# A change to a kernel

A Trainium2 kernel in raw Bass. Each change is traced through the code before it is run; then its result is given, and at the end why.

## The inputs

The reference program's inputs, by name, type and shape:

~~~text
L0_attn_x: float32 [4, 1024, 128]
L0_attn_ln_gamma: float32 [128]
L0_attn_ln_beta: float32 [128]
L0_attn_w_qkv: float32 [128, 3072]
L0_attn_w_out: float32 [1024, 128]
L0_attn_b_out: float32 [128]
L0_ffn_w_gate: float32 [352, 128]
L0_ffn_w_up: float32 [352, 128]
L0_ffn_w_down: float32 [128, 352]
~~~

## The kernel

This version passes the check below. Parts that the changes do not touch are left out, as marked.

~~~python
import itertools
from contextlib import ExitStack
import numpy as np
import concourse.bass as bass
from concourse import mybir
F32 = mybir.dt.float32
F32R = mybir.dt.float32r
I32 = mybir.dt.int32
ALU = mybir.AluOpType
ACT = mybir.ActivationFunctionType
AX = mybir.AxisListType
PART = 128
BATCH, TOKENS, D = 4, 1024, 128
HEADS, HD = 16, 64
INNER = HEADS * HD
FFN = 352
BLOCK = 16
EPS = 1e-5
SCALE = HD ** -0.5
TILES = BATCH * TOKENS // PART
# ... lines 21 to 24 left out
CH = 512
RING = 8
STEPS = 2 * JT
HALF = TPB // 2
SETS = 3
FIRST_KEYS = 2
QUARTER = CH // 2
KSL = [(0, 128), (128, 128), (256, FFN - 256)]
GT = 4
GROUPS = TILES // GT
# ... lines 35 to 38 left out
def wait(engine, semaphore, value):
    if value > 0:
        engine.wait_ge(semaphore, value)
def each(scale, blocks):
    return scale[:, 0:blocks].unsqueeze(2).broadcast_to([PART, blocks, BLOCK])
def block_program(nc, ctx, x_d, gamma_d, beta_d, wqkv_d, wout_d, bout_d, wg_d, wu_d, wd_d,
                  cos_d, sin_d, ident_d, sums_d, recips_d, out_d):
    def sb(name, shape, dt=F32):
        return ctx.enter_context(nc.sbuf_tensor(name, shape, dt))
    def sem(name):
        return ctx.enter_context(nc.semaphore(name))
# ... lines 50 to 53 left out
    ident = sb("ident", [PART, PART])
# ... lines 55 to 78 left out
    ln_columns = sb("ln_columns", [PART, 13 * TILES])
    y_amax = sb("y_amax", [PART, 2, CH // BLOCK])
    y_recip = sb("y_recip", [PART, 2, CH // BLOCK])
    y_exp = sb("y_exp", [PART, CH])
    y_scale = sb("y_scale", [PART, 2, CH // BLOCK])
    h_scale = sb("h_scale", [PART, 2, GT * FFN // BLOCK])
    amax = sb("amax", [PART, 96])
    qrecip = sb("qrecip", [PART, 96])
    qscale = sb("qscale", [PART, 96])
    wgT = sb("wgT", [PART, FFN])
    wuT = sb("wuT", [PART, FFN])
    wdT = sb("wdT", [PART, 3, D])
    flat = "p a n -> p (a n)"
    probs_flat = probs[:, :].rearrange("p r a n -> p (r a n)")
    ln_stats = ln_columns[:, 0:6 * TILES].rearrange("p (t s) -> p t s", s=6)
    ln_mean, ln_var, ln_tmp0, ln_tmp1, ln_tmp2, ln_rstd, ln_shift = (
        ln_columns[:, (6 + i) * TILES:(7 + i) * TILES] for i in range(7))
    W_COLS = 6 * D + FFN
    w_raw, w_quant = probs_flat[:, 0:2 * TOKENS], probs_flat[:, 2 * TOKENS:4 * TOKENS]
# ... lines 98 to 105 stand in the diff
    mx = ctx.enter_context(nc.psum_tensor("mx", [PART, 2, CH], F32))
# ... lines 107 to 113 stand in the diff
    const_done, one_rows_done = sem("const_done"), sem("one_rows_done")
    bias_added = sem("bias_added")
    xn_done, xnT_ps, xnT_done = sem("xn_done"), sem("xnT_ps"), sem("xnT_done")
    wq_done, wT_ps, wT_done = sem("wq_done"), sem("wT_ps"), sem("wT_done")
    pair_in, wout_in = [sem("even_pair_in"), sem("odd_pair_in")], sem("wout_in")
    mx_full, mx_free, ms_full, ms_free = (sem(n) for n in ("mx_full", "mx_free", "ms_full", "ms_free"))
    po_copied = sem("po_copied")
    cos_done, swap_in = sem("cos_done"), [sem("swap_k_in"), sem("swap_q_in")]
    rotated, hi_done, lo_done = sem("rotated"), sem("hi_done"), sem("lo_done")
    mask_done, key_part = sem("mask_done"), sem("key_part")
    maxcol_done = sem("maxcol_done")
    st_ps, exp_done, pv_ps, key_sum = sem("st_ps"), sem("exp_done"), sem("pv_ps"), sem("key_sum")
    recip_done, norm_done = sem("recip_done"), sem("norm_done")
    sums_out, sums_in, recips_out, recips_in = (sem(n) for n in ("sums_out", "sums_in", "recips_out", "recips_in"))
    stats_done, roots_begun, seeds_done, rstd_done = (sem(n) for n in ("stats_done", "roots_begun", "seeds_done",
                                                                       "rstd_done"))
    y_normalised, y_max_done, y_scale_done = sem("y_normalised"), sem("y_max_done"), sem("y_scale_done")
    y_recip_done, y_scaled, y_exp_done = sem("y_recip_done"), sem("y_scaled"), sem("y_exp_done")
    w_val_done, y_val_done, yq_done = sem("w_val_done"), sem("y_val_done"), sem("yq_done")
    h_own_done = sem("h_own_done")
    gu_ps, tanh_done, h_done = sem("gu_ps"), sem("tanh_done"), sem("h_done")
    h_val_done, hq_done, hT_ps, hT_done = sem("h_val_done"), sem("hq_done"), sem("hT_ps"), sem("hT_done")
# ... lines 136 to 155 left out
    order += [("Y", GROUPS - 2, 0), ("Y", GROUPS - 1, 0)]
# ... lines 157 to 166 left out
    def over_pairs(pair, after={}):
# ... lines 168 to 171 left out
    def over_groups(group, after={}):
        for g in range(GROUPS):
# ... lines 174 to 180 left out
    def _(sp):
# ... lines 182 to 185 left out
        sp.dma_start(ident[:, :], ident_d).then_inc(ln_in, 16)
        sp.dma_start(gamma[:, :], gamma_d.rearrange("(d a) -> d a", a=1)).then_inc(ln_in, 16)
        sp.dma_start(beta[:, :], beta_d.rearrange("(d a) -> d a", a=1)).then_inc(ln_in, 16)
        wait(sp, const_done, 1)
        for m, w in enumerate((wg_d, wu_d)):
            for c, (k0, kn) in enumerate(KSL):
                sp.dma_start(w_raw[0:kn, (3 * m + c) * D:(3 * m + c + 1) * D],
                             w[k0:k0 + kn, :]).then_inc(ffw_in, 16)
        sp.dma_start(w_raw[:, 6 * D:6 * D + FFN], wd_d).then_inc(ffw_in, 16)
# ... lines 195 to 218 left out
        def return_reciprocals(F, c):
# ... lines 220 to 223 left out
            wait(sp, norm_done, n - 1)
# ... lines 225 to 227 left out
        def pair(P):
            F, L = P - 1, P + 2
# ... lines 230 to 251 left out
        for g in range(GROUPS):
            sp.wait_ge(y_done, g + 1)
            sp.dma_start(out_d[g * GT:(g + 1) * GT, :, :].rearrange("t p d -> p t d"),
                         resid[:, g * GT:(g + 1) * GT, :]).then_inc(stored, 16)
        sp.wait_ge(stored, 16 * GROUPS)
    @block.gpsimd
    def _(pool):
# ... lines 259 to 261 left out
        nc.gpsimd.memset(w_raw[:, :], 0.0).then_inc(const_done, 1)
# ... lines 263 to 266 left out
        def add_step(P, i):
# ... lines 268 to 270 left out
            wait(pool, exp_done, STEPS * P + i + 1)
# ... lines 272 to 281 left out
        def link(ins):
            ins.then_inc(pool_step, 1)
            chain[0] += 1
            pool.wait_ge(pool_step, chain[0])
        def round_and_scale(val, exp, scale, blocks):
            b3 = val.rearrange("p (b k) -> p b k", k=BLOCK)
            link(nc.gpsimd.tensor_tensor(val, val, exp, ALU.add))
            link(nc.gpsimd.tensor_tensor(val, val, exp, ALU.subtract))
            return nc.gpsimd.tensor_tensor(b3, b3, each(scale, blocks),
                                           ALU.mult)
        def round_weights():
            pool.wait_ge(w_val_done, 1)
            round_and_scale(w_quant[:, 0:W_COLS], w_work[:, 0:W_COLS], qscale, W_COLS // BLOCK).then_inc(wq_done, 1)
        def y_scales(g):
            pool.wait_ge(y_max_done, g + 1)
            nc.gpsimd.tensor_scalar(y_scale[:, g % 2], y_amax[:, g % 2], 1.0 / 6.0, 1e-12, ALU.mult, ALU.max)\
              .then_inc(y_scale_done, 1)
        def scale_y(g):
            pool.wait_ge(y_recip_done, g + 1)
            link(nc.gpsimd.tensor_scalar(y_recip[:, g % 2], y_recip[:, g % 2], TIES_DOWN, None, ALU.mult))
            y = y_val[g].rearrange("p (b k) -> p b k", k=BLOCK)
            nc.gpsimd.tensor_tensor(y, y, each(y_recip[:, g % 2], CH // BLOCK), ALU.mult).then_inc(y_scaled, 1)
        def round_y(g):
            pool.wait_ge(y_val_done, g + 1)
# ... lines 306 to 312 stand in the diff
            me, se, mo, so = (ln_stats[:, rows, i] for i in (1, 2, 4, 5))
            link(nc.gpsimd.tensor_tensor(mean, me, mo, ALU.add))
            link(nc.gpsimd.tensor_scalar(mean, mean, 0.5, None, ALU.mult))
            link(nc.gpsimd.tensor_tensor(tmp0, me, mo, ALU.subtract))
            link(nc.gpsimd.tensor_tensor(tmp0, tmp0, tmp0, ALU.mult))
            link(nc.gpsimd.tensor_scalar(tmp0, tmp0, 0.25, None, ALU.mult))
            link(nc.gpsimd.tensor_tensor(var, se, so, ALU.add))
            link(nc.gpsimd.tensor_scalar(var, var, 1.0 / D, None, ALU.mult))
            link(nc.gpsimd.tensor_tensor(var, var, tmp0, ALU.add))
            nc.gpsimd.tensor_scalar(tmp0, var, EPS, None, ALU.add).then_inc(roots_begun, 1)
            pool.wait_ge(roots_begun, root)
        def newton(y, rows, root):
            t, a = ln_tmp0[:, rows], ln_tmp1[:, rows]
            pool.wait_ge(seeds_done, root)
            for _ in range(3):
                link(nc.gpsimd.tensor_tensor(a, y, y, ALU.mult))
                link(nc.gpsimd.tensor_tensor(a, a, t, ALU.mult))
                link(nc.gpsimd.tensor_scalar(a, a, -0.5, 1.5, ALU.mult, ALU.add))
                link(nc.gpsimd.tensor_tensor(y, y, a, ALU.mult))
        def twice(rows, root):
            tmp0, tmp1 = ln_tmp0[:, rows], ln_tmp1[:, rows]
            newton(ln_rstd[:, rows], rows, root - 1)
            link(nc.gpsimd.tensor_tensor(tmp1, ln_rstd[:, rows], ln_rstd[:, rows], ALU.mult))
            link(nc.gpsimd.tensor_tensor(tmp0, tmp1, ln_var[:, rows], ALU.mult))
            nc.gpsimd.tensor_scalar(tmp0, tmp0, EPS, None, ALU.add).then_inc(roots_begun, 1)
            pool.wait_ge(roots_begun, root)
        def shift(rows):
            link(nc.gpsimd.tensor_tensor(ln_shift[:, rows], ln_mean[:, rows], ln_rstd[:, rows], ALU.mult))
            nc.gpsimd.tensor_scalar(ln_shift[:, rows], ln_shift[:, rows], -1.0, None, ALU.mult).then_inc(rstd_done, 1)
        def attention_norm(P, i):
# ... lines 343 to 347 left out
            if (P, i) == (4, 1):
                newton(ln_tmp2[:, rows], rows, 2)
                link(nc.gpsimd.tensor_tensor(ln_rstd[:, rows], ln_rstd[:, rows], ln_tmp2[:, rows], ALU.mult))
# ... lines 351 to 375 left out
        def normalise(F, c):
# ... lines 377 to 379 left out
            nc.gpsimd.tensor_tensor(t, t, rsum[:, bass.ts(c, CH)], ALU.mult).then_inc(norm_done, 1)
# ... lines 381 to 388 left out
        def pair(P):
            F, N, L = P - 1, P + 1, P + 2
# ... lines 391 to 413 left out
        def group(g, q):
            if g < GROUPS - 1:
# ... lines 416 to 421 left out
        def last_scales():
            y_scales(GROUPS - 2)
            y_scales(GROUPS - 1)
        def last_scaled():
            scale_y(GROUPS - 2)
            scale_y(GROUPS - 1)
            round_y(GROUPS - 2)
        over_groups(group, {0: last_variance, 1: last_roots, 2: last_scales, 3: last_scaled, 4: lambda: round_y(GROUPS - 1)})
    @block.scalar
    def _(act):
        act.wait_ge(ln_in, 48)
        for c in range(2):
            act.wait_ge(xnT_ps, c + 1)
            nc.scalar.activation(xnT[:, bass.ts(c, CH)], halves[c], ACT.Identity, bias=beta[:, 0:1],
                                 scale=gamma[:, 0:1]).then_inc(xnT_done, 1)
        def ffn_weights():
            for m, wT in enumerate((wgT, wuT)):
                act.wait_ge(wT_ps, m + 1)
                nc.scalar.activation(wT[:, :], st[1][:, m, 0:FFN], ACT.Copy).then_inc(wT_done, 1)
            act.wait_ge(wT_ps, 3)
            nc.scalar.activation(wdT[:, 0:2, :].rearrange("p c d -> p (c d)"), halves[0][:, 0:2 * D], ACT.Copy)\
              .then_inc(wT_done, 1)
            kn = KSL[2][1]
            nc.scalar.activation(wdT[0:kn, 2, :], halves[0][0:kn, 2 * D:3 * D], ACT.Copy).then_inc(wT_done, 1)
        def normalise_x(b, c):
# ... lines 447 to 451 left out
            for t in range(HALF * c, HALF * c + HALF):
                j = b * TPB + t
                nc.scalar.activation(xn[:, t, :], resid[:, j, :], ACT.Identity, bias=ln_shift[:, j:j + 1],
                                     scale=ln_rstd[:, j:j + 1]).then_inc(xn_done, 1)
        def normalise_y(g):
# ... lines 457 to 459 left out
            for t in range(GT):
                j = g * GT + t
                nc.scalar.activation(y_val[g][:, t * D:(t + 1) * D], resid[:, j, :], ACT.Identity,
                                     bias=ln_shift[:, j:j + 1], scale=ln_rstd[:, j:j + 1]).then_inc(y_normalised, 1)
        def x_evac(b, c):
            filled(act, ("X", b, c))
            nc.scalar.activation(xnT[:, b * TOKENS + c * CH:b * TOKENS + (c + 1) * CH], ms[:, :], ACT.Identity,
                                 bias=beta[:, 0:1], scale=gamma[:, 0:1]).then_inc(ms_free, 1)
        def y_evac(g):
            filled(act, ("Y", g, 0))
            nc.scalar.activation(yT[:, g * CH:(g + 1) * CH], ms[:, :], ACT.Copy).then_inc(ms_free, 1)
        def exp(P, i):
# ... lines 472 to 480 left out
            nc.scalar.activation(probs[:, step_n % RING], st[step_n % 2][:, :], ACT.Exp, scale=SCALE)\
              .then_inc(exp_done, 1)
        def v_evac(N, u):
            filled(act, ("V", N, u))
            wait(act, pv_ps, STEPS * (N - 1))
            nc.scalar.activation(v[:, N % 2, HALF * u:HALF * u + HALF].rearrange("p t d -> p (t d)"), ms[:, :], ACT.Copy)\
              .then_inc(ms_free, 1)
        def sum_copy(F, c):
            filled(act, ("S", F, c))
            wait(act, sums_out, 16 * (2 * F + c - 1))
            nc.scalar.activation(sums[:, c, :], ms[:, 0:QUARTER], ACT.Copy).then_inc(ms_free, 1)
        def po_copy(F, c):
# ... lines 493 to 495 left out
            nc.scalar.activation(oT[:, F % 2, bass.ts(c, CH)], po[:, :], ACT.Copy).then_inc(po_copied, 1)
        def hi(L, s):
            act.wait_ge(rotated, 2 * L + s + 1)
            wait(act, st_ps, STEPS * (L - SETS + 1))
            nc.scalar.activation(heads[:, L % SETS, s, 0], raw[s], ACT.Copy).then_inc(hi_done, 1)
        def pair(P):
            F, L = P - 1, P + 2
            for d in range(JT):
                if present(P):
                    exp(P, 2 * d)
                    exp(P, 2 * d + 1)
                if d == 5 and present(L):
                    hi(L, 0)
                if d == 6 and L == 0:
                    ffn_weights()
                if d == 7 and present(L):
                    hi(L, 1)
                for kind, X, u in units_at(P, d):
                    if kind == "V":
                        v_evac(X, u)
# ... lines 516 to 522 stand in the diff
                    po_copy(P, 0)
                for kind, X, u in units_at(P, d):
                    if kind == "S":
                        sum_copy(X, u)
                    if kind == "X":
                        x_evac(X, u)
                    if kind == "Y":
                        y_evac(X)
                if P % PPB == 5 and P < PAIRS - PPB and d in (0, 2):
# ... lines 532 to 565 stand in the diff
        chain = [0]
        def link(ins):
            ins.then_inc(step, 1)
            chain[0] += 1
            dve.wait_ge(step, chain[0])
        def rsqrt(y, t, a):
            link(nc.vector.tensor_scalar(y.bitcast(I32), t.bitcast(I32), 1, None, ALU.logical_shift_right))
            link(nc.vector.tensor_scalar(y.bitcast(I32), y.bitcast(I32), -1.0, float(RSQRT_SEED),
                                         ALU.mult, ALU.add))
            for _ in range(3):
                link(nc.vector.scalar_tensor_tensor(a, y, -0.5, y, ALU.mult, ALU.mult))
                link(nc.vector.tensor_tensor(a, a, t, ALU.mult))
                link(nc.vector.scalar_tensor_tensor(y, a, 1.5, y, ALU.add, ALU.mult))
        def half_statistics(b, half):
            for t in range(b * TPB + HALF * half, b * TPB + HALF * half + HALF):
                nc.vector.bn_stats(ln_stats[:, t, :], resid[:, t, :]).then_inc(stats_done, 1)
        def tile_statistics(b):
            for half in range(2):
                half_statistics(b, half)
        def columns(b):
            return (m[:, b * TPB:(b + 1) * TPB] for m in (ln_mean, ln_var, ln_tmp0, ln_tmp1, ln_tmp2, ln_rstd))
        def variance(b):
            mean, var, tmp0, tmp1, tmp2, rstd = columns(b)
            me, se, mo, so = (ln_stats[:, b * TPB:(b + 1) * TPB, i] for i in (1, 2, 4, 5))
            link(nc.vector.tensor_tensor(mean, me, mo, ALU.add))
            link(nc.vector.tensor_scalar(mean, mean, 0.5, None, ALU.mult))
            link(nc.vector.tensor_tensor(tmp0, me, mo, ALU.subtract))
            link(nc.vector.scalar_tensor_tensor(tmp0, tmp0, 0.25, tmp0, ALU.mult, ALU.mult))
            link(nc.vector.tensor_tensor(var, se, so, ALU.add))
            link(nc.vector.scalar_tensor_tensor(var, var, 1.0 / D, tmp0, ALU.mult, ALU.add))
            link(nc.vector.tensor_scalar(tmp0, var, EPS, None, ALU.add))
        def first_root(b):
            mean, var, tmp0, tmp1, tmp2, rstd = columns(b)
            rsqrt(rstd, tmp0, tmp1)
        def second_root(b):
            mean, var, tmp0, tmp1, tmp2, rstd = columns(b)
            link(nc.vector.tensor_tensor(tmp1, rstd, rstd, ALU.mult))
            link(nc.vector.tensor_tensor(tmp0, tmp1, var, ALU.mult))
            link(nc.vector.tensor_scalar(tmp0, tmp0, EPS, None, ALU.add))
            rsqrt(tmp2, tmp0, tmp1)
# ... lines 606 to 619 stand in the diff
            link(nc.vector.tensor_tensor(val, val, exp, ALU.add))
            link(nc.vector.tensor_tensor(val, val, exp, ALU.subtract))
            return nc.vector.tensor_tensor(blocked(val), blocked(val), each(scale, blocks),
                                           ALU.mult)
        def rounding_constants(exp):
            return nc.vector.tensor_scalar(exp, exp, 1.0, ROUND_C, ALU.max, ALU.mult)
        def normalise_first():
            for t in range(TPB):
                nc.vector.tensor_scalar(xn[:, t, :], resid[:, t, :], ln_mean[:, t:t + 1], ln_rstd[:, t:t + 1],
                                        ALU.subtract, ALU.mult).then_inc(xn_done, 1)
        dve.wait_ge(x_in[0], 16)
        tile_statistics(0)
        dve.wait_ge(stats_done, TPB)
        variance(0)
        first_root(0)
        second_root(0)
        normalise_first()
        dve.wait_ge(ln_in, 48)
        nc.vector.tensor_tensor(mask[:, :], ident[:, 0:HALF], ident[:, HD:HD + HALF], ALU.add).then_inc(mask_done, 1)
# ... lines 639 to 646 stand in the diff
            t, half = u // 2, u % 2
            dve.wait_ge(mx_full, 16 * N + u + 1)
            banks = (mx, st[0], st[1])[u % 3] if N == 0 and u < 12 else mx
            nc.vector.tensor_reduce(negmax[:, t // HALF, :, t % HALF, half], banks[:, :], AX.X, ALU.max, negate=True)\
              .then_inc(mx_free, 1)
        def max_columns(N, c):
            dve.wait_ge(mx_free, 16 * N + 8 * c + 8)
            nc.vector.tensor_reduce(maxcol[:, c].rearrange("p (a k) -> p a k", a=2)[:, :, 0:HALF], negmax[:, c], AX.X,
                                    ALU.min).then_inc(maxcol_done, 1)
        def spread_maxima(N, c):
            filled(dve, ("B", N, c))
            if N > 0:
                dve.wait_ge(st_ps, STEPS * (N - 1) + JT * (c + 1))
            tiles = [PART, HALF, PART]
            nc.vector.tensor_tensor(max_rows[:, bass.ts(c, CH)].rearrange("p (t q) -> p t q", t=HALF),
                                    ms[:, 0:PART].unsqueeze(1).broadcast_to(tiles),
                                    mask[:, :].unsqueeze(2).broadcast_to(tiles), ALU.mult).then_inc(ms_free, 1)
        def first_keys(P, c, a):
            dve.wait_ge(exp_done, STEPS * P + JT * c + FIRST_KEYS)
# ... lines 666 to 669 left out
        def rope_parts(L, u):
# ... lines 671 to 674 left out
            wait(dve, lo_done, 2 * (L - 1) + s + 1)
            wait(dve, swap_in[s], 64 * L)
            nc.vector.tensor_tensor(raw[s][:, part], ms[:, :], cos[:, part], ALU.mult).then_inc(cos_done, 1)
            nc.vector.tensor_tensor(sin_part[:, s, part], ms[:, :], sin[:, part], ALU.mult).then_inc(ms_free, 1)
        def reciprocals(F, c):
            dve.wait_ge(sums_in, 16 * (2 * F + c) + 16)
            nc.vector.reciprocal(spread[:, c, :], spread[:, c, :]).then_inc(recip_done, 1)
        def accumulate(F, u):
# ... lines 683 to 689 left out
            nc.vector.tensor_tensor(t, ms[:, :], t, ALU.add).then_inc(ms_free, 1)
        def pair(P):
            F = P - 1
            for d in range(JT):
# ... lines 694 to 708 left out
                if d == 3 and present(F) and present(P):
                    reciprocals(F, 1)
                if d == 7 and present(P):
                    reciprocals(P, 0)
# ... lines 713 to 748 left out
        def seed(y, rows):
            y = y[:, rows].bitcast(I32)
            nc.vector.tensor_scalar(y, y, -1.0, float(RSQRT_SEED), ALU.mult, ALU.add).then_inc(seeds_done, 1)
        def maxima_y(g):
            dve.wait_ge(y_normalised, GT * (g + 1))
            if g >= 2:
                dve.wait_ge(y_scale_done, g - 1)
            nc.vector.tensor_reduce(y_amax[:, g % 2], blocked(y_val[g]), AX.X, ALU.max, apply_absolute_value=True)\
              .then_inc(y_max_done, 1)
        def reciprocals_y(g):
            dve.wait_ge(y_scale_done, g + 1)
            if g >= 2:
                dve.wait_ge(y_scaled, g - 1)
            nc.vector.reciprocal(y_recip[:, g % 2], y_scale[:, g % 2]).then_inc(y_recip_done, 1)
        def exponents_y(g):
            dve.wait_ge(y_scaled, g + 1)
            wait(dve, yq_done, g)
            exponents(y_val[g], y_exp[:, :]).then_inc(y_exp_done, 1)
        def constants_y(g):
            dve.wait_ge(y_exp_done, g + 1)
            rounding_constants(y_exp[:, :]).then_inc(y_val_done, 1)
        quantise_weights()
        over_pairs(pair)
# ... lines 772 to 783 stand in the diff
                wait(dve, tanh_done, GT * g + t + 1)
                link(nc.vector.scalar_tensor_tensor(h, e, 1.0, gate[:, 0:FFN], ALU.add, ALU.mult))
                nc.vector.scalar_tensor_tensor(h, h, 0.5, up[:, 0:FFN], ALU.mult, ALU.mult).then_inc(h_done, 1)
            if g < 2:
                accumulate(PAIRS - 1, g)
                read_out(dve, ("O", PAIRS - 1, g))
                half_statistics(BATCH - 1, g)
            if g == 0:
                reciprocals(PAIRS - 1, 1)
                filled(dve, ("S", PAIRS - 1, 1))
            if g == 2:
                seed_shift(ln_rstd, batch_rows(BATCH - 1), BATCH + 2)
                seed(ln_rstd, batch_rows(BATCH - 1))
            if g in (3, 4):
                for last in range(GROUPS - 2, GROUPS):
                    (maxima_y, reciprocals_y)[g - 3](last)
# ... lines 800 to 813 stand in the diff
        def add_residual(g):
            wait(dve, down_ps, g + 1)
            t = resid[:, g * GT:(g + 1) * GT, :]
# ... lines 817 to 824 stand in the diff
        pe.wait_ge(ln_in, 48)
        pe.wait_ge(const_done, 1)
        pe.wait_ge(one_rows_done, 2)
        for c in range(2):
            pe.wait_ge(xn_done, HALF * c + HALF)
            for t in range(HALF):
                last = nc.tensor.transpose(halves[c][:, bass.ts(t, PART)], xn[:, HALF * c + t, :], ident[:, :])
            last.then_inc(xnT_ps, 1)
        def ffn_weights():
            pe.wait_ge(wq_done, 1)
            pe.wait_ge(xnT_done, 2)
            for m in range(2):
                for c, (k0, kn) in enumerate(KSL):
                    last = nc.tensor.transpose(st[1][:, m, k0:k0 + kn], w_quant[0:kn, (3 * m + c) * D:(3 * m + c + 1) * D],
                                               ident[0:kn, 0:kn])
                last.then_inc(wT_ps, 1)
            for c, (k0, kn) in enumerate(KSL):
                last = nc.tensor.transpose(halves[0][0:kn, c * D:(c + 1) * D], w_quant[:, 6 * D + k0:6 * D + k0 + kn],
                                           ident[:, :])
            last.then_inc(wT_ps, 1)
        def bank(unit):
            wait(pe, ms_free, order_of[unit])
        def scores(P, i):
# ... lines 848 to 854 left out
            wait(pe, exp_done, step_n - 1)
# ... lines 856 to 859 left out
            for n, (stationary, moving) in enumerate(terms):
                for a in range(2):
                    rows = slice(HD * a, HD * a + HD)
                    last = mm(st[step_n % 2][:, a], stationary[rows], moving[rows], start=(n == 0), stop=(n == 3))
            last.then_inc(st_ps, 1)
        def times_v(step_n):
# ... lines 866 to 870 left out
            if jt == 0:
                wait(pe, po_copied, 2 * P + c)
            for a in range(2):
                last = mm(po[HD * a:HD * a + HD, :], v[:, P % 2, jt, HD * a:HD * a + HD],
                          probs[:, step_n % RING, a], start=(jt == 0), stop=(jt == JT - 1))
            last.then_inc(pv_ps, 1)
        def batch(X):
            return xnT[:, (X // PPB) * TOKENS:(X // PPB + 1) * TOKENS]
        def project_v(N, u):
            bank(("V", N, u))
            pe.wait_ge(pair_in[N % 2], 16 * (N // 2 + 1))
            for t in range(HALF):
                last = mm(ms[:, bass.ts(t, PART)], batch(N)[:, bass.ts(HALF * u + t, PART)], wqkv[:, N % 2, 2, :],
                          start=True, stop=True)
            last.then_inc(ms_full, 1)
        def project_kq(L, u):
# ... lines 887 to 893 left out
            mm(ms[:, :], wqkv[:, L % 2, 1 - s, :], batch(L)[:, bass.ts(c, CH)], start=True, stop=True)\
                .then_inc(ms_full, 1)
        def max_scores(N, u):
            t, half = u // 2, u % 2
            banks = mx
            if N == 0 and u < 12:
                banks = (mx, st[0], st[1])[u % 3]
                wait(pe, mx_free, u - 2)
                if u == 1:
                    pe.wait_ge(wT_done, 4)
            else:
                wait(pe, mx_free, 16 * N + u)
            if u == 0:
                pe.wait_ge(hi_done, 2 * N + 2)
            for a in range(2):
                rows = slice(HD * a, HD * a + HD)
                last = mm(banks[:, a, :], heads[rows, N % SETS, 1, 0, bass.ts(t, PART)],
                          heads[rows, N % SETS, 0, 0, bass.ts(half, CH)], start=True, stop=True)
            last.then_inc(mx_full, 1)
        def max_transpose(N, c):
            bank(("B", N, c))
            pe.wait_ge(maxcol_done, 2 * N + c + 1)
            nc.tensor.transpose(ms[:, 0:PART], maxcol[:, c, :], ident[:, :]).then_inc(ms_full, 1)
        def softmax_sums(F, c):
# ... lines 918 to 920 left out
            for part in (first_sum, psum_keys):
                for j in range(4):
                    a, quarter = j // 2, bass.ts(j % 2, QUARTER)
                    last = mm(ms[32 * j:32 * j + 32, 0:QUARTER], ones[:, 0:32], part[:, c, a, quarter],
                              start=part is first_sum, stop=part is psum_keys)
            last.then_inc(ms_full, 1)
        def output_projection(F, u):
# ... lines 928 to 930 left out
            for t in range(HALF):
                last = mm(ms[:, bass.ts(t, D)], oT[:, F % 2, bass.ts(HALF * u + t, PART)], wout[:, :],
                          start=True, stop=True)
            last.then_inc(ms_full, 1)
        def pair(P):
            for d in range(JT):
# ... lines 937 to 952 left out
                if (P, d) == (LAST_P, 0):
                    pe.wait_ge(mx_free, 16 * PAIRS)
                    gate_and_up(0, (0,))
# ... lines 956 to 961 left out
                    if kind == "S":
                        softmax_sums(X, u)
                    if kind == "X":
                        transpose_xn(X, u)
                    if kind == "Y":
                        transpose_y(X)
        def transpose_xn(b, c):
            bank(("X", b, c))
            pe.wait_ge(xn_done, TPB * b + HALF * c + HALF)
            for t in range(HALF):
                last = nc.tensor.transpose(ms[:, bass.ts(t, PART)], xn[:, HALF * c + t, :], ident[:, :])
            last.then_inc(ms_full, 1)
        def transpose_y(g):
            bank(("Y", g, 0))
            pe.wait_ge(yq_done, g + 1)
            for t in range(GT):
                last = nc.tensor.transpose(ms[:, bass.ts(t, PART)], y_val[g][:, bass.ts(t, D)], ident[:, :])
            last.then_inc(ms_full, 1)
        def gate_and_up(g, tiles):
# ... lines 981 to 1008 stand in the diff
                    last = mm(po[:, t * D:(t + 1) * D], hT[0:kn, at:at + PART], wdT[0:kn, c, :],
                              start=(c == 0), stop=(c == 2))
            last.then_inc(down_ps, 1)
        def last_y(g):
# ... lines 1013 to 1033 stand in the diff
    inv = (1.0 / np.float32(10000.0) ** (np.arange(0, HD, 2, dtype=np.float32) / np.float32(HD))).astype(np.float32)
    ang = np.arange(TOKENS, dtype=np.float32)[None, :] * inv[:, None]
    c, s = np.cos(ang).astype(np.float32), np.sin(ang).astype(np.float32)
    return np.concatenate([c, c, c, c]), np.concatenate([s, -s, s, -s])
def kernel(**inputs):
    import numpy as _np
    import concourse.bacc as _bacc
    from concourse import mybir as _mybir
    from concourse.bass_utils import run_bass_kernel_spmd as _run
    nc = _bacc.Bacc("TRN2", target_bir_lowering=False, num_devices=1)
    arrays, args = {}, []
    for name in _INS:
        a = _np.ascontiguousarray(inputs[name])
        arrays[f"in_{name}_dram"] = a
        args.append(nc.dram_tensor(f"in_{name}_dram", a.shape, _mybir.dt.from_np(a.dtype), kind="ExternalInput").ap())
    cos, sin = rope_tables()
    for name, a in (("cos", cos), ("sin", sin), ("ident", _np.eye(PART, dtype=_np.float32))):
        arrays[f"in_{name}_dram"] = _np.ascontiguousarray(a)
        args.append(nc.dram_tensor(f"in_{name}_dram", a.shape, _mybir.dt.float32, kind="ExternalInput").ap())
    for name in ("sums", "recips"):
        args.append(nc.dram_tensor(name, (2, TOKENS), _mybir.dt.float32, kind="Internal").ap())
# ... lines 1055 to 1059 left out
~~~

## The check

Each version is built for the chip and then run in the instruction-level simulator with its race detector on. The run must end, and the outputs must be finite and agree with the reference within bounds. A version can fail by a data race, a semaphore race, a deadlock, NaN or inf, wrong values, a read of memory that it has not written, or a refusal by the build. The simulator fills memory that was never written with NaN and refuses most reads of bytes that still belong to an earlier tile. The race detector takes semaphore waits and drains, with what follows from them, as order. Queue order serves between TensorE's matmuls and transposes, except in the row-tile case below; on another engine it does not order a compute instruction's write after an earlier compute instruction's read, whatever the distance. It also counts as data races, when nothing orders them, two engines on one PSUM bank and 32-partition quadrant, reads included; two matmuls from different row tiles of one tiling mode into one bank and quadrant; and two Pool instructions in which different Q7 cores both read or both write the same 16 partitions, the cores being counted from each operand's start partition. A wait on an engine's compute instruction covers its earlier compute instructions. Most reads of SBUF or PSUM bytes last written under another tensor's name are refused, padding included.

## Change 1, to the kernel above

~~~diff
--- before.py
+++ after.py
@@ -98,8 +98,8 @@
     w_work = psum_keys[:, :].rearrange("p c a n -> p (c a n)")
     yT = xnT
     y_val = [xnT[:, g * CH:(g + 1) * CH] for g in range(GROUPS)]
-    tanh_all, h_all = ([probs_flat[:, (i + 2 * q) * GT * FFN:(i + 2 * q + 1) * GT * FFN] for q in range(2)]
-                    for i in range(2))
+    tanh_all = probs_flat[:, 0:GT * FFN]
+    h_all = [probs_flat[:, (1 + r) * GT * FFN:(2 + r) * GT * FFN] for r in range(3)]
     hT = probs_flat[:, 4 * GT * FFN:4 * GT * FFN + GT * 3 * PART]
     h_exp = [t[:, :].rearrange("p c a n -> p (c a n)")[:, 0:GT * FFN] for t in (psum_keys, first_sum)]
     st = [ctx.enter_context(nc.psum_tensor(f"st{i}", [PART, 2, CH], F32)) for i in range(2)]
@@ -107,7 +107,8 @@
     ms = ctx.enter_context(nc.psum_tensor("ms", [PART, CH], F32))
     po = ctx.enter_context(nc.psum_tensor("po", [PART, CH], F32))
     halves = [st[0][:, c] for c in range(2)]
-    gate_up = [mx, st[1], st[0]]
+    gate_up, hT_banks = [mx, st[1]], [ms, halves[1]]
+    h_amax, h_recip = (halves[0][:, i * PART:i * PART + GT * FFN // BLOCK] for i in range(2))
     ln_in, tables_in, bout_in = sem("ln_in"), sem("tables_in"), sem("bout_in")
     x_in, ffw_in = [sem(f"x{b}_in") for b in range(BATCH)], sem("ffw_in")
     step = sem("step")
@@ -306,7 +307,7 @@
             round_and_scale(y_val[g], y_exp[:, :], y_scale[:, g % 2], CH // BLOCK).then_inc(yq_done, 1)
         def round_h(g, q):
             pool.wait_ge(h_val_done, g + 1)
-            round_and_scale(h_all[q], h_exp[q], h_scale[:, q], GT * FFN // BLOCK).then_inc(hq_done, 1)
+            round_and_scale(h_all[g % 3], h_exp[q], h_scale[:, q], GT * FFN // BLOCK).then_inc(hq_done, 1)
         def variance(rows, statistics, root):
             pool.wait_ge(stats_done, statistics)
             mean, var, tmp0, tmp1 = (m[:, rows] for m in (ln_mean, ln_var, ln_tmp0, ln_tmp1))
@@ -516,7 +517,7 @@
                 if (P, d) == (LAST_P, 0):
                     act.wait_ge(pv_ps, STEPS * PAIRS - JT + FIRST_KEYS)
                     act.wait_ge(key_part, 4 * PAIRS)
-                    gate_tanh(0, 0, (0,))
+                    gate_tanh(0, (0,))
                 if d == 0 and present(F):
                     po_copy(F, 1)
                 if d == 4 and present(P):
@@ -532,34 +533,35 @@
                     normalise_x(P // PPB + 1, d // 2)
                 if P % PPB == 3 and PPB < P < PAIRS and d in (1, 2):
                     normalise_y(2 * (P // PPB - 1) + d - 1)
-        def gate_tanh(g, q, tiles):
+        def gate_tanh(g, tiles):
             for t in tiles:
                 n = GT * g + t
                 wait(act, gu_ps, n + 1)
-                nc.scalar.activation(tanh_all[q][:, t * FFN:(t + 1) * FFN], gate_up[n % 3][:, 0, 0:FFN], ACT.Tanh,
+                nc.scalar.activation(tanh_all[:, t * FFN:(t + 1) * FFN], gate_up[n % 2][:, 0, 0:FFN], ACT.Tanh,
                                      scale=0.5).then_inc(tanh_done, 1)
         def copy_hT(g):
             kn = KSL[2][1]
             for t in range(GT):
                 wait(act, hT_ps, GT * g + t + 1)
                 at = t * 3 * PART
-                nc.scalar.activation(hT[:, at:at + 2 * PART], ms[:, 0:2 * PART], ACT.Copy)
-                nc.scalar.activation(hT[0:kn, at + 2 * PART:at + 3 * PART], ms[0:kn, 2 * PART:3 * PART],
+                nc.scalar.activation(hT[:, at:at + 2 * PART], hT_banks[t % 2][:, 0:2 * PART], ACT.Copy)
+                nc.scalar.activation(hT[0:kn, at + 2 * PART:at + 3 * PART], hT_banks[t % 2][0:kn, 2 * PART:3 * PART],
                                      ACT.Copy).then_inc(hT_done, 1)
         def group(g, q):
-            gate_tanh(g, q, (3,))
+            gate_tanh(g, (2, 3))
             if g < GROUPS - 1:
-                gate_tanh(g + 1, 1 - q, (0, 1, 2))
-            if g > 0:
-                copy_hT(g - 1)
+                gate_tanh(g + 1, (0, 1))
+            if g > 1:
+                copy_hT(g - 2)
         def last_normalised():
             normalise_y(GROUPS - 2)
             normalise_y(GROUPS - 1)
         over_pairs(pair)
         act.wait_ge(key_sum, keys_added(PAIRS, 0))
         act.wait_ge(pv_ps, STEPS * PAIRS)
-        gate_tanh(0, 0, (1, 2))
+        gate_tanh(0, (1,))
         over_groups(group, {2: last_normalised, 4: lambda: y_evac(GROUPS - 2), 5: lambda: y_evac(GROUPS - 1)})
+        copy_hT(GROUPS - 2)
         copy_hT(GROUPS - 1)
     @block.vector
     def _(dve):
@@ -606,14 +608,14 @@
             link(nc.vector.tensor_tensor(rstd, rstd, tmp2, ALU.mult))
         def blocked(y):
             return y.rearrange("p (b k) -> p b k", k=BLOCK)
-        def block_scales(x, scale, blocks):
-            am, sc, rs = (b[:, 0:blocks] for b in (amax, scale, qrecip))
+        def block_scales(x, scale, blocks, maxima, reciprocals):
+            am, sc, rs = (b[:, 0:blocks] for b in (maxima, scale, reciprocals))
             link(nc.vector.tensor_reduce(am, blocked(x), AX.X, ALU.max, apply_absolute_value=True))
             link(nc.vector.tensor_scalar(sc, am, 1.0 / 6.0, 1e-12, ALU.mult, ALU.max))
             link(nc.vector.reciprocal(rs, sc))
             link(nc.vector.tensor_scalar(rs, rs, TIES_DOWN, None, ALU.mult))
-        def scaled(x, val, blocks):
-            return nc.vector.tensor_tensor(blocked(val), blocked(x), each(qrecip, blocks), ALU.mult)
+        def scaled(x, val, blocks, reciprocals):
+            return nc.vector.tensor_tensor(blocked(val), blocked(x), each(reciprocals, blocks), ALU.mult)
         def exponents(val, exp):
             return nc.vector.tensor_scalar(exp.bitcast(I32), val.bitcast(I32), EXPONENT, None, ALU.bitwise_and)
         def round_and_scale(val, exp, scale, blocks):
@@ -639,8 +641,8 @@
         dve.wait_ge(mask_done, 1)
         def quantise_weights():
             dve.wait_ge(ffw_in, 16 * 7)
-            block_scales(w_raw[:, 0:W_COLS], qscale, W_COLS // BLOCK)
-            link(scaled(w_raw[:, 0:W_COLS], w_quant[:, 0:W_COLS], W_COLS // BLOCK))
+            block_scales(w_raw[:, 0:W_COLS], qscale, W_COLS // BLOCK, amax, qrecip)
+            link(scaled(w_raw[:, 0:W_COLS], w_quant[:, 0:W_COLS], W_COLS // BLOCK, qrecip))
             link(exponents(w_quant[:, 0:W_COLS], w_work[:, 0:W_COLS]))
             rounding_constants(w_work[:, 0:W_COLS]).then_inc(w_val_done, 1)
         def row_maxima(N, u):
@@ -772,12 +774,12 @@
         dve.wait_ge(pv_ps, STEPS * PAIRS - JT + FIRST_KEYS)
         dve.wait_ge(key_part, 4 * PAIRS)
         def gated(g, q):
-            wait(dve, hT_ps, GT * (g - 1))
+            wait(dve, hT_ps, GT * (g - 2))
             for t in range(GT):
-                e, h = tanh_all[q][:, t * FFN:(t + 1) * FFN], h_all[q][:, t * FFN:(t + 1) * FFN]
-                gate, up = (gate_up[(GT * g + t) % 3][:, half] for half in range(2))
-                if t == 3 and g > 1:
-                    add_residual(g - 2)
+                e, h = tanh_all[:, t * FFN:(t + 1) * FFN], h_all[g % 3][:, t * FFN:(t + 1) * FFN]
+                gate, up = (gate_up[t % 2][:, half] for half in range(2))
+                if t == 2 and g > 2:
+                    add_residual(g - 3)
                 if g == 0 and t == 1:
                     dve.wait_ge(key_sum, keys_added(PAIRS, 0))
                     dve.wait_ge(pv_ps, STEPS * PAIRS)
@@ -800,14 +802,14 @@
             wait(dve, h_done, GT * g + GT)
             if g > 1:
                 dve.wait_ge(hq_done, g - 1)
-            block_scales(h_all[q], h_scale[:, q], GT * FFN // BLOCK)
-            link(scaled(h_all[q], h_all[q], GT * FFN // BLOCK))
-            link(exponents(h_all[q], h_exp[q]))
+            block_scales(h_all[g % 3], h_scale[:, q], GT * FFN // BLOCK, h_amax, h_recip)
+            link(scaled(h_all[g % 3], h_all[g % 3], GT * FFN // BLOCK, h_recip))
+            link(exponents(h_all[g % 3], h_exp[q]))
             if g < GROUPS - 1:
                 rounding_constants(h_exp[q]).then_inc(h_val_done, 1)
             else:
                 link(rounding_constants(h_exp[q]))
-                round_and_scale(h_all[q], h_exp[q], h_scale[:, q], GT * FFN // BLOCK).then_inc(h_own_done, 1)
+                round_and_scale(h_all[g % 3], h_exp[q], h_scale[:, q], GT * FFN // BLOCK).then_inc(h_own_done, 1)
             if g in (4, 5):
                 exponents_y(GROUPS + g - 6)
                 constants_y(GROUPS + g - 6)
@@ -817,8 +819,8 @@
             nc.vector.tensor_tensor(t, po.rearrange("p (t d) -> p t d", t=GT), t, ALU.add)\
               .then_inc(y_done, 1)
         over_groups(gated)
-        add_residual(GROUPS - 2)
-        add_residual(GROUPS - 1)
+        for g in range(GROUPS - 3, GROUPS):
+            add_residual(g)
     @block.tensor
     def _(pe):
         mm = nc.tensor.matmul
@@ -981,28 +983,28 @@
             read_out(pe, ("Y", g, 0))
             for t in tiles:
                 n = GT * g + t
-                wait(pe, h_done, n - 2)
-                banks = gate_up[n % 3]
+                wait(pe, h_done, n - 1)
+                banks = gate_up[n % 2]
                 for half, wT in ((0, wgT), (1, wuT)):
                     last = mm(banks[:, half, 0:FFN], yT[:, g * CH + t * PART:g * CH + (t + 1) * PART], wT[:, :],
                               start=True, stop=True)
                 last.then_inc(gu_ps, 1)
-        def transpose_h(g, q, t):
-            wait(pe, hT_done, GT * g + t)
+        def transpose_h(g, t):
+            wait(pe, hT_done, GT * g + t - 1)
             for c, (k0, kn) in enumerate(KSL):
-                last = nc.tensor.transpose(ms[0:kn, c * PART:(c + 1) * PART],
-                                           h_all[q][:, t * FFN + k0:t * FFN + k0 + kn], ident[:, :])
+                last = nc.tensor.transpose(hT_banks[t % 2][0:kn, c * PART:(c + 1) * PART],
+                                           h_all[g % 3][:, t * FFN + k0:t * FFN + k0 + kn], ident[:, :])
             last.then_inc(hT_ps, 1)
-        def down(g, q):
+        def down(g):
             if g == GROUPS - 1:
                 pe.wait_ge(h_own_done, 1)
             else:
                 wait(pe, hq_done, g + 1)
             wait(pe, y_done, g)
-            transpose_h(g, q, 0)
+            transpose_h(g, 0)
             for t in range(GT):
                 if t + 1 < GT:
-                    transpose_h(g, q, t + 1)
+                    transpose_h(g, t + 1)
                 wait(pe, hT_done, GT * g + t + 1)
                 for c, (k0, kn) in enumerate(KSL):
                     at = (3 * t + c) * PART
@@ -1013,21 +1015,22 @@
             transpose_y(g)
             read_out(pe, ("Y", g, 0))
         def group(g, q):
-            gate_and_up(g, (3,))
+            gate_and_up(g, (2, 3))
             if g < 2:
                 output_projection(PAIRS - 1, g)
             if g == 1:
                 read_out(pe, ("O", PAIRS - 1, 1))
             if g < GROUPS - 1:
-                gate_and_up(g + 1, (0, 1, 2))
-            if g > 0:
-                down(g - 1, 1 - q)
+                gate_and_up(g + 1, (0, 1))
+            if g > 1:
+                down(g - 2)
         over_pairs(pair, {-2: ffn_weights})
         pe.wait_ge(exp_done, STEPS * PAIRS)
         pe.wait_ge(po_copied, 2 * PAIRS)
-        gate_and_up(0, (1, 2))
+        gate_and_up(0, (1,))
         over_groups(group, {4: lambda: last_y(GROUPS - 2), 5: lambda: last_y(GROUPS - 1)})
-        down(GROUPS - 1, 1)
+        down(GROUPS - 2)
+        down(GROUPS - 1)
 _INS = ['L0_attn_x', 'L0_attn_ln_gamma', 'L0_attn_ln_beta', 'L0_attn_w_qkv', 'L0_attn_w_out',
         'L0_attn_b_out', 'L0_ffn_w_gate', 'L0_ffn_w_up', 'L0_ffn_w_down']
 def rope_tables():
~~~

### Trace

1. The diff, hunk by hunk.
- Hunk 1: one `tanh_all` at `probs_flat` columns 0..1408; three `h_all` at 1408..2816, 2816..4224, 4224..5632. `hT` still starts at 5632.
- Hunk 2: `gate_up` becomes `[mx, st[1]]`; `hT_banks = [ms, halves[1]]`; `h_amax`, `h_recip` are PSUM views of `halves[0]`, columns 0..88 and 128..216.
- Hunk 3: Pool `round_h` uses `h_all[g % 3]`.
- Hunks 4, 5: ScalarE tanh indexes `n % 2`; groups run tiles (2,3) then (0,1); `copy_hT` lags two groups and reads `hT_banks[t % 2]`.
- Hunks 6, 7: `block_scales` and `scaled` take their buffers as arguments; the weights keep `amax`, `qrecip`.
- Hunks 8 to 10: `gated` waits `hT_ps >= 4(g-2)`, adds residual `g-3` at t = 2, uses `h_amax`, `h_recip`; three trailing residuals.
- Hunks 11, 12: TensorE waits `h_done >= n-1`, `hT_done >= 4g+t-1`; `down` lags two groups.

2. Are the PSUM operands legal? GROUPS = 8, blocks = 1408/16 = 88. `tensor_reduce` writes fp32 to PSUM. `tensor_scalar(sc, am, ...)`, `reciprocal(rs, sc)` and `tensor_scalar(rs, rs, ...)` each have at most one PSUM input. `scaled` has `x` in SBUF and `each(h_recip)` in PSUM: one. The Trainium skill's "PSUM — Partial Sum Buffer" allows VectorE 4-byte writes and one PSUM tensor input. Pool reads only `h_scale`, which stays in SBUF. Both views are written in `block_scales` before being read, with `link` between. Transposes into `halves[1]` reach column 384 of 512. Legal.

3. Who else touches st[0]? `halves[0]` and `halves[1]` are 512 fp32 each, so separate banks. The last attention readers are the `exp` calls. VectorE reaches `block_scales` of group 0 after `dve.wait_ge(pv_ps, STEPS * PAIRS)` and after `tanh_done >= 4`; those tanh instructions follow every `exp` on ScalarE, and the wait covers earlier ones. TensorE waits `exp_done >= STEPS * PAIRS` before any write to `halves[1]`. From then on bank `halves[0]` belongs to VectorE alone.

4. Gate banks. Tile n writes `gate_up[n % 2]` after `h_done >= n-1`, which means VectorE finished tile n-2, the previous reader. n = 2 waits 1; n = 17 waits 16; n = 31 waits 30. VectorE's tile n-2 waited `tanh_done >= n-1`, so ScalarE's read is covered. `t % 2` equals `(4g+t) % 2`. Tile 1 writes st[1] after the `exp_done` wait. ScalarE and VectorE on one tile are ordered by `tanh_done`.

5. Single tanh buffer: can tanh n overwrite slot t under the read of tile n-4? ScalarE waits `gu_ps >= n+1`; TensorE issued that after `h_done >= n-1`. That increment covers VectorE's read of tile n-4. Closed. First use: tile 0 occupies the same columns 0..352 and is guarded by the `pv_ps` wait at `(LAST_P, 0)`; tile 1 follows `act.wait_ge(pv_ps, STEPS * PAIRS)`. `h_all[0]` tile 0 is at 1408..1760, the old address; `h_all[1]`, `h_all[2]` are first written after VectorE's full `key_sum` and `pv_ps` waits at g = 0, t = 1.

6. Three h buffers. `gated(g)` overwrites the buffer of group g-3. `hT_ps >= 4(g-2)` means the transposes of groups 0..g-3 are complete: g = 3 waits 4, g = 7 waits 20. Those transposes followed `hq_done >= g-2`, so Pool's writes are covered. `h_exp[q]` and `h_scale[:, q]` reuse sits behind `hq_done >= g-1`, Pool's group g-2.

7. Transpose banks. Tile m = 4g+t waits `hT_done >= m-1`: the copy of m-2, the last reader of that bank, is done. Tile m-1 is in the other bank. ScalarE's write into the `hT` slot t of group g follows `hT_ps >= 4g+t+1`, later on TensorE than group g-1's matmuls; matmuls complete in program order per the Trainium skill's "TensorE: Matmul & The Clock Gate". `po` is rewritten after `y_done >= g`.

8. `ms` shared with other users. `down(0)` now runs in group 2, after `read_out(pe, ("O", PAIRS - 1, 1))` in group 1. The body of `over_groups` is left out; its hooks are named `after`. `transpose_y(6)` follows `group(4)`, that is `down(2)`, whose last wait is `hT_done >= 12`, so all copies out of `ms` are done. `last_y` ends in `read_out`, so `down(3)` writes `ms` only after `y_evac(6)`. Likewise `last_y(7)` sits between `down(3)` and `down(4)`. ScalarE has the matching order: `copy_hT(2)`, `y_evac(6)`, tanh, `copy_hT(3)`, `y_evac(7)`.

9. Deadlock in the steady loop? TensorE order: gu(g;2,3), gu(g+1;0,1), down(g-2). VectorE `gated(g)` start needs `down(g-3)` transposes, issued in TensorE group g-1 after gu(g;0,1). gu(g,0) waits `h_done >= 4g-1`, gu(g,1) waits 4g: both from `gated(g-1)`. `down(g-3)` needs `hq_done >= g-2` (after `gated(g-3)`), `y_done >= g-3` (residual g-4, added in `gated(g-1)` at t = 2), and `copy_hT(g-3)`, which ScalarE issues after tanh(g;0,1). All precede. gu(g,2) waits `h_done >= 4g+1`, tile 0 of `gated(g)`. `add_residual(g-3)` waits `down_ps >= g-2`, from `down(g-3)`, ahead of gu(g,2). With g = 3: `hT_ps >= 4`, `down_ps >= 1`, both from `down(0)` in group 2. No cycle here.

10. The y tail against it. `round_y(6)` on Pool needs `constants_y(6)` at the end of `gated(4)`. TensorE needs `yq_done >= 7` after `group(4)`. Pool's `group` body is left out; `round_h` is the `hq_done` producer. `last_scaled` (hook 3) needs `reciprocals_y` from `gated(4)` and `y_val_done >= 7`. `gated(4)` needs `hq_done >= 3`, `hT_ps >= 8` (`down(1)`), tiles 16..19. TensorE group 4 then needs `hq_done >= 3` for `down(2)`, a weaker demand than the former `down(3)`. `gated(5)` needs `hT_ps >= 12`, from `down(2)`, ahead of `last_y(6)`. `yq_done >= 8` after `group(5)` needs `constants_y(7)` at the end of `gated(5)`, which needs gu(5;2,3), issued after `last_y(6)`; `exponents_y(7)` waits `yq_done >= 7`. gu(6;0,1) reads yT group 6 after `last_y(6)`; gu(7;0,1) follows `last_y(7)`. In group 0, gu(0;2,3) waits `h_done` 1 and 2, supplied before `accumulate` waits on `output_projection`; gu(1,1) waits 4, also before it. The chain resolves.

11. Tail. `gated(7)` adds residual 4; the loop adds 5, 6, 7: eight in all. `down(6)` needs `y_done >= 6` (residual 5, needing `down(5)` in group 7) and `hq_done >= 7`. `down(7)` needs `h_own_done` and `y_done >= 7`, from `down(6)`. `copy_hT` runs 0..5 in groups, then 6 and 7: 32 increments. Tanh and gate counts: 1+1+16+14 = 32 each.

12. Weighing. No fault is established by the printed lines. The riskiest new access is the transpose into `hT_banks[t % 2]` under the weaker wait, closed by `wait(pe, hT_done, GT * g + t - 1)`; next is the single `tanh_all`, closed through `wait(pe, h_done, n - 1)` and `gu_ps`. Remaining risk lies in the left-out hook order and in the builder's handling of a broadcast PSUM operand. The version is expected to pass.

Verdict before the run: it passes the check (chance of passing: 77 in 100).

### Result

The version passed the check.

## Why change 1 passed

A near version failed with a data race:

~~~text
PsumBankConflict: PSUM bank conflict (core 0): DVE WRITE(mx) and the earlier PE WRITE(mx) both use PSUM bank 4, partitions 0-31, and nothing orders them: the earlier instruction is PE instruction #7434 and engine DVE is only synchronized with PE instructions through #7429.
Prior Instruction I-19537 :  PE Matmult wait:S[h_done]>=4 out=[dt.float32@mx_set:[[1024, 128], [1, 352]]] in=[dt.float32@wgT_set:[[352, 128], [1, 352]], dt.float32@xnT_set+768:[[4096, 128], [1, 128]]] start_tensor_calc=True stop_tensor_calc=True tile_size=(128, 128) tile_position=(0, 0) 
[cut]
~~~

From that version to this one (the hunks that bear on the fault; 12 others are left out):

~~~diff
--- before.py
+++ after.py
@@ -108,6 +108,6 @@
     po = ctx.enter_context(nc.psum_tensor("po", [PART, CH], F32))
     halves = [st[0][:, c] for c in range(2)]
-    gate_up = [mx, st[1], st[0]]
-    h_amax, h_recip = (mx[:, i, FFN:FFN + GT * FFN // BLOCK] for i in range(2))
+    gate_up, hT_banks = [mx, st[1]], [ms, halves[1]]
+    h_amax, h_recip = (halves[0][:, i * PART:i * PART + GT * FFN // BLOCK] for i in range(2))
     ln_in, tables_in, bout_in = sem("ln_in"), sem("tables_in"), sem("bout_in")
     x_in, ffw_in = [sem(f"x{b}_in") for b in range(BATCH)], sem("ffw_in")
@@ -774,10 +775,10 @@
         dve.wait_ge(key_part, 4 * PAIRS)
         def gated(g, q):
-            wait(dve, hT_ps, GT * (g - 1))
+            wait(dve, hT_ps, GT * (g - 2))
             for t in range(GT):
-                e, h = tanh_all[q][:, t * FFN:(t + 1) * FFN], h_all[q][:, t * FFN:(t + 1) * FFN]
-                gate, up = (gate_up[(GT * g + t) % 3][:, half] for half in range(2))
-                if t == 3 and g > 1:
-                    add_residual(g - 2)
+                e, h = tanh_all[:, t * FFN:(t + 1) * FFN], h_all[g % 3][:, t * FFN:(t + 1) * FFN]
+                gate, up = (gate_up[t % 2][:, half] for half in range(2))
+                if t == 2 and g > 2:
+                    add_residual(g - 3)
                 if g == 0 and t == 1:
                     dve.wait_ge(key_sum, keys_added(PAIRS, 0))
~~~

The riskiest edit moves VectorE's `h_amax` and `h_recip` into PSUM. The Trainium skill's "PSUM — Partial Sum Buffer" states that two engines on one bank and quadrant collide even at disjoint columns.

The near version used `mx[:, i, FFN:FFN + GT * FFN // BLOCK]`, columns 352..440 of the banks whose columns 0..352 take the gate and up matmuls, with `gate_up = [mx, st[1], st[0]]`. The message's matmul writes 352 columns of `mx` from `wgT` and `xnT_set+768` after `S[h_done]>=4`. That is tile n = 6: 6·128 = 768, 6 % 3 = 0, and the wait value 4 is n − 2 under three banks. VectorE's write is likely the `tensor_reduce` in `block_scales` of group 0, which follows `h_done` 4 with no wait on tile 6.

This version drops `st[0]` from `gate_up` and puts both views in `halves[0]`, 512 fp32, one whole bank. TensorE's tail writes go to `mx`, `st[1]`, `ms`, `po` and `halves[1]`. The earlier users of `st[0]` are covered. Every `exp` precedes tanh 1 to 3 on ScalarE, and VectorE waits `tanh_done` 4. The score matmuls precede `pv_ps` reaching `STEPS * PAIRS`, which VectorE waits for at t = 1.

The pass comes from the simulator. A chip run is not run.

The trace in hindsight. Step 3 decided it: `halves[0]` is a bank of its own, with VectorE as its sole user after the `pv_ps` and `tanh_done` waits. Step 12 ranked the `hT_banks` transposes as riskiest, but the near version's failure points at the bank chosen for `h_amax` and `h_recip`. Steps 8 and 10 rested on left-out lines: the body of `over_groups`, `read_out`, and Pool's `group`. The pass settles both doubts of step 12 for the build and the simulator: the hook order closes no cycle, and the builder accepts `each(h_recip)` as a broadcast PSUM input.

To carry over. When VectorE scratch moves into PSUM, check every engine that touches the whole bank during the scratch's lifetime, not only the columns it occupies. Spare columns beside a matmul output, in its bank and quadrant, collide unless the two engines are ordered.
